# A change to a kernel

A Trainium2 kernel in raw Bass. Each change is traced through the code before it is run; then its result is given, and at the end why.

## The inputs

From the reference program:

~~~python
kernel_name = 'mk_decoder_preln_d1_seqx_r4_8d13db'
~~~

The reference program's inputs, by name, type and shape:

~~~text
x: float32 [1, 2048, 256]
ctx_1024: float32 [1, 1601, 256]
mask_BxS2_ik0: int32 [1, 1601]
L0_attn_Wq: float32 [256, 256]
L0_attn_Wk: float32 [256, 256]
L0_attn_Wv: float32 [256, 256]
L0_xattn_Wq: float32 [256, 256]
L0_xattn_bq: float32 [256]
L0_xattn_Wk: float32 [256, 256]
L0_xattn_bk: float32 [256]
L0_xattn_Wv: float32 [256, 256]
L0_xattn_bv: float32 [256]
L0_ffn_w1: float32 [1024, 256]
L0_ffn_conv_w: float32 [1024, 1, 3]
L0_ffn_conv_b: float32 [1024]
L0_ffn_w2: float32 [256, 1024]
~~~

## The kernel

This version passes the check below. Parts that the changes do not touch are left out, as marked.

~~~python
from contextlib import ExitStack
import numpy as np
import concourse.bass as bass
from concourse import mybir
P = 128
T = 2048
D = 256
TILES = T // P
CH = D // P
S2 = 1601
KT = (S2 + P - 1) // P
LAST = S2 - (KT - 1) * P
H = 16
W = D // H
F = 1024
FT = F // P
BANK = 512
QB = T // BANK
HG = 4
GROUPS = H // HG
EPS = 1e-5
QMAX = 127.0
TINY = 1e-5
ROUND = 12582912.0
# ... lines 25 to 27 left out
C_ROW = MASK_ROW + 3
ROWS = C_ROW + 2
# ... lines 30 to 32 left out
I32 = mybir.dt.int32
# ... lines 34 to 38 left out
class Steps:
    def __init__(self, engine, sem):
        self.engine, self.sem, self.n = engine, sem, 0
# ... lines 42 to 45 left out
    def need(self, n):
        self.engine.wait_ge(self.sem, n)
    def then(self, instruction):
        self.need(self.mark(instruction))
def build(nc, x, ctx_in, mask, wa, wx, bx, w1, w2, cw, cb, cos, sin, out):
    with ExitStack() as whole:
        def sb(stack, name, shape, dt=F32):
            return stack.enter_context(nc.sbuf_tensor(name, shape, dt))
        def ps(stack, name, shape, dt=F32):
            return stack.enter_context(nc.psum_tensor(name, shape, dt))
# ... lines 56 to 61 stand in the diff
        w2q = sb(whole, "w2q", [P, FT, D], BF16)
        wmean = sb(whole, "wmean", [P, 2])
        wmean_inv = sb(whole, "wmean_inv", [P, 2])
        cw_sb = sb(whole, "cw_sb", [P, FT, 3])
        cb_sb = sb(whole, "cb_sb", [P, FT])
        stats = sb(whole, "stats", [P, TILES, 6])
        meanvar = sb(whole, "meanvar", [P, TILES, 2])
# ... lines 69 to 74 stand in the diff
        v_steps = Steps(nc.vector, dve_own)
        p_steps = Steps(nc.gpsimd, pool_own)
        a_steps = Steps(nc.scalar, act_own)
        PER = TILES // QB
        def norm_stats(dve, var_ready, loaded=None):
            for c in range(QB):
                if loaded:
                    dve.wait_ge(loaded[c], 16)
                for t in range(c * PER, (c + 1) * PER):
                    n = v_steps.mark(nc.vector.bn_stats(stats[:, t, :], x_sb[:, t, :]))
                v_steps.need(n)
                for t in range(c * PER, (c + 1) * PER):
                    n = v_steps.mark(nc.vector.bn_aggr(meanvar[:, t, :], stats[:, t, :]))
                v_steps.need(n)
                part = slice(c * PER, (c + 1) * PER)
                nc.vector.tensor_scalar(var_eps[:, part], meanvar[:, part, 1], EPS, None, ALU.add).then_inc(var_ready, 1)
        def norm_root(act, var_ready, std_ready):
            for c in range(QB):
                part = slice(c * PER, (c + 1) * PER)
                act.wait_ge(var_ready, c + 1)
                nc.scalar.activation(std[:, part], var_eps[:, part], ACT.Sqrt).then_inc(std_ready, 1)
        def norm_apply(dve, std_ready, normed, normed_ready):
            for c in range(QB):
                part = slice(c * PER, (c + 1) * PER)
# ... lines 99 to 103 left out
        def transpose_group(pe, src, bank, c, t0):
            for t in range(PER):
                last = nc.tensor.transpose(bank[:, t * P:(t + 1) * P], src[:, t0 + t, c * P:(c + 1) * P], ident[:])
            return last
        with ExitStack() as attn:
# ... lines 109 to 114 left out
            with ExitStack() as st:
                normed = sb(st, "normed1", [P, TILES, D])
                normedT = sb(st, "normedT1", [P, CH, T])
# ... lines 118 to 124 left out
                tp = [ps(st, f"tp1_{i}", [P, BANK]) for i in range(2)]
# ... lines 126 to 128 left out
                x_loaded = [sem(f"x_loaded{c}") for c in range(QB)]
# ... lines 130 to 136 left out
                tp_full = sem("tp1_full")
                tp_copied = sem("tp1_copied")
# ... lines 139 to 147 left out
                def _(sp):
                    for c in range(QB):
                        sp.dma_start(x_sb[:, c * PER:(c + 1) * PER, :],
# ... lines 151 to 156 stand in the diff
                    act.dma_start(w1f[:].rearrange("p (c f) -> p c f", c=CH), w1).then_inc(ffn_loaded, 16)
                    act.dma_start(w2f[:].rearrange("p (c f) -> p c f", c=FT), w2).then_inc(ffn_loaded, 16)
                    act.dma_start(cw_sb[:], cw).then_inc(ffn_loaded, 16)
                    act.dma_start(cb_sb[:], cb).then_inc(ffn_loaded, 16)
                    norm_root(act, var1, std1)
                    def copy_normedT(tb):
                        for c in range(CH):
                            n = tb * CH + c
                            act.wait_ge(tp_full, n + 1)
                            nc.scalar.activation(normedT[:, c, tb * BANK:(tb + 1) * BANK], tp[n % 2][:], ACT.Copy).then_inc(tp_copied, 1)
                    copy_normedT(0)
                    for tb in range(QB):
                        if tb + 1 < QB:
                            copy_normedT(tb + 1)
                        for j in range(2):
                            n = tb * 2 + j
                            act.wait_ge(v_full, n + 1)
                            nc.scalar.activation(v_sb[:, 2 * n:2 * n + 2, :], v_ps[n % 2][:].rearrange("p (t d) -> p t d", t=2),
                                                 ACT.Copy).then_inc(v_copied, 1)
                @block.gpsimd
                def _(pool):
# ... lines 178 to 187 left out
                    for n in range(2 * QB):
                        dst = (qT, kT)[n % 2]
                        cols = slice(n // 2 * BANK, (n // 2 + 1) * BANK)
# ... lines 191 to 253 left out
            with ExitStack() as st:
# ... lines 255 to 271 left out
                x1_done = sem("x1_done")
# ... lines 273 to 335 left out
                def _(act):
                    def exps(i):
                        act.wait_ge(bias_ready, i + 1)
                        if i < 2:
                            act.wait_ge(probs_clear, i + 1)
                        else:
                            act.wait_ge(tp_full, through[i - 2])
                        wide = width(i)
                        nc.scalar.activation(probs[i % 2][:, 0:wide], s_ps[:, 0:wide], ACT.Exp, bias=bias[:, i:i + 1],
                                             scale=SCALE, accum_out=total[:, i:i + 1]).then_inc(probs_ready, 1)
                    exps(0)
                    for i in range(TILES):
                        if i + 1 < TILES:
                            exps(i + 1)
                        for g in own(i, 0):
                            copy_group(act, lambda o, s: nc.scalar.activation(o, s, ACT.Copy), g)
                @block.vector
                def _(dve):
                    def row_max(i):
                        dve.wait_ge(s_full, i + 1)
                        v_steps.then(nc.vector.tensor_reduce(neg_max[:, i:i + 1], s_ps[:, 0:width(i)], AX.X, ALU.max, negate=True))
                        nc.vector.tensor_scalar(bias[:, i:i + 1], neg_max[:, i:i + 1], SCALE, None, ALU.mult).then_inc(bias_ready, 1)
                    def residual(i):
                        dve.wait_ge(probs_ready, i + 1)
                        v_steps.then(nc.vector.reciprocal(total_inv[:, i:i + 1], total[:, i:i + 1]))
# ... lines 361 to 366 stand in the diff
                            row_max(i + 1)
                        if i:
                            residual(i - 1)
                        for g in own(i, 1):
                            copy_group(dve, nc.vector.tensor_copy, g)
                    residual(TILES - 1)
                @block.gpsimd
                def _(pool):
                    for i in range(2):
                        nc.gpsimd.memset(probs[i][:], 0.0).then_inc(probs_clear, 1)
                    for n, (src, dst) in enumerate(((w1f, w1q), (w2f, w2q))):
                        flat = dst[:].rearrange("p a b -> p (a b)")
                        p_steps.then(nc.gpsimd.tensor_scalar(w_round[:], src[:], wmean_inv[:, n:n + 1], 1.0, ALU.mult, ALU.min))
                        p_steps.then(nc.gpsimd.tensor_scalar(w_round[:], w_round[:], -1.0, ROUND, ALU.max, ALU.add))
                        p_steps.then(nc.gpsimd.tensor_scalar(flat, w_round[:], ROUND, None, ALU.subtract))
        with ExitStack() as cross:
            key_feats = sb(cross, "key_feats", [P, H, KT * P], BF16)
# ... lines 384 to 401 stand in the diff
                key_tok = [sb(st, f"key_tok{i}", [P, H, FW], BF16) for i in range(NFK)]
                tp = [ps(st, f"tp3_{i}", [P, BANK]) for i in range(2)]
# ... lines 404 to 412 stand in the diff
                normed2 = sem("normed2_ready")
                tp_full = sem("tp3_full")
                tp_copied = sem("tp3_copied")
                ctx_full = sem("ctx_full")
                q_full = sem("q_full")
                q_ready = sem("q_ready")
# ... lines 419 to 424 left out
                tok_ready = sem("tok_ready")
                kf_full = sem("kf_full")
                kf_copied = sem("kf_copied")
                mask_done = sem("mask_done")
# ... lines 429 to 451 stand in the diff
                            act.wait_ge(kv_read, 2 * s + 1)
                            if s >= NFK:
                                act.wait_ge(kf_full, 2 * (s - NFK + 1))
                            nc.scalar.activation(key_tok[b][0:k, :, 0:W], k_f[0:k, b, :].rearrange("p (h w) -> p h w", h=H),
                                                 ACT.Copy).then_inc(high_ready, 1)
                        if 1 <= s <= KT:
                            k, b = keys_in(s - 1), (s - 1) % NFK
                            act.wait_ge(rest_ready, s)
                            nc.scalar.activation(key_tok[b][0:k, :, W:2 * W], k_rest[0:k, b, :].rearrange("p (h w) -> p h w", h=H),
                                                 ACT.Copy).then_inc(middle_ready, 1)
                        if s >= 2:
                            k, b = keys_in(s - 2), (s - 2) % NFK
                            act.wait_ge(rest2_ready, s - 1)
                            act.wait_ge(middle_ready, s - 1)
                            nc.scalar.activation(key_tok[b][0:k, :, 2 * W:3 * W], k_rest2[0:k, b, :].rearrange("p (h w) -> p h w", h=H),
# ... lines 467 to 480 stand in the diff
                    nc.gpsimd.memset(values_sb[:, :, :, W:W + 1], 1.0)
                    for b in range(NFK):
                        n = p_steps.mark(nc.gpsimd.memset(key_tok[b][:], 0.0))
                    p_steps.need(n)
                    for b in range(NFK):
                        nc.gpsimd.memset(key_tok[b][:, :, C_ROW:ROWS], 1.0).then_inc(mask_done, 1)
                    for s in range(KT + 1):
                        if s < KT:
                            k, b = keys_in(s), s % NFK
                            pool.wait_ge(high_ready, s + 1)
                            nc.gpsimd.tensor_tensor(k_rest[0:k, b, :].rearrange("p (h w) -> p h w", h=H), k_f[0:k, b, :].rearrange("p (h w) -> p h w", h=H),
                                                    key_tok[b][0:k, :, 0:W], ALU.subtract).then_inc(rest_ready, 1)
                        if s:
                            k, b = keys_in(s - 1), (s - 1) % NFK
                            pool.wait_ge(middle_ready, s)
                            nc.gpsimd.tensor_tensor(k_rest2[0:k, b, :].rearrange("p (h w) -> p h w", h=H), k_rest[0:k, b, :].rearrange("p (h w) -> p h w", h=H),
# ... lines 497 to 502 stand in the diff
                    v_steps.then(nc.vector.tensor_tensor(mask_rest[:], mask_f[:], mask_parts[:, :, 0], ALU.subtract))
                    v_steps.then(nc.vector.tensor_copy(mask_parts[:, :, 1], mask_rest[:]))
                    v_steps.then(nc.vector.tensor_tensor(mask_f[:], mask_rest[:], mask_parts[:, :, 1], ALU.subtract))
# ... lines 506 to 511 stand in the diff
                            n = 2 * kt + half
                            dve.wait_ge(kf_full, n + 1)
                            nc.vector.tensor_copy(key_feats[0:ROWS, half * H // 2:(half + 1) * H // 2, kt * P:(kt + 1) * P],
                                                  kf_ps[n % 2][0:ROWS, :, :]).then_inc(kf_copied, 1)
                    for kt in range(KT):
                        k, b = keys_in(kt), kt % NFK
                        dve.wait_ge(kv_full, kt + 1)
                        if kt >= NFK:
                            dve.wait_ge(kf_full, 2 * (kt - NFK + 1))
                        nc.vector.tensor_tensor(k_f[0:k, b, :], kv_ps[kt % 2][0:k, 0:D], bx_sb[0:k, 1, :], ALU.add).then_inc(kv_read, 1)
                        nc.vector.tensor_tensor(values_sb[0:k, kt, :, 0:W], kv_ps[kt % 2][0:k, D:2 * D].rearrange("p (h w) -> p h w", h=H),
                                                bx_sb[0:k, 2, :].rearrange("p (h w) -> p h w", h=H), ALU.add).then_inc(kv_read, 1)
                        nc.vector.tensor_copy(key_tok[b][0:k, :, MASK_ROW:C_ROW],
                                              mask_parts[0:k, kt:kt + 1, :].to_broadcast([k, H, 3])).then_inc(mask_done, 1)
                        if kt >= 3:
# ... lines 527 to 552 stand in the diff
                    for n in range(NCG):
                        a, b = ctx_groups[n // CH]
                        if n >= 2:
                            pe.wait_ge(tp_copied, n - 1)
                        for j in range(a, b):
                            k = keys_in(j)
# ... lines 559 to 566 stand in the diff
                        pe.wait_ge(mask_done, NFK + kt + 1)
                        for half in range(2):
                            n = 2 * kt + half
                            if n >= 2:
                                pe.wait_ge(kf_copied, n - 1)
                            for h in range(H // 2):
                                last = nc.tensor.transpose(kf_ps[n % 2][0:ROWS, h, :], key_tok[b][:, half * H // 2 + h, 0:ROWS], ident_b[:])
                            last.then_inc(kf_full, 1)
                    for kt in range(KT):
# ... lines 576 to 578 left out
                        for c in range(CH):
                            last = nc.tensor.matmul(kv_ps[kt % 2][0:k, :], ctxT[:, c, kt * P:kt * P + k],
                                                    wx_sb[:, c, 1:3, :].rearrange("p a d -> p (a d)"), start=c == 0, stop=c == CH - 1)
                        last.then_inc(kv_full, 1)
                        if kt >= 3:
# ... lines 584 to 605 stand in the diff
QT = BANK // P
ROUNDS = QB * GROUPS
STEPS = KT
CHUNKS = 4
NMAX = QT * HG * CHUNKS
OUT_STEP = 2
# ... lines 612 to 614 left out
LEAD = OUT_STEP + 1
# ... lines 616 to 623 left out
class Step:
    def __init__(self, qb, s):
        self.static = isinstance(qb, int)
        self.n = qb * BLOCK_STEPS + s
        self.k = s % STEPS
        self.round = qb * GROUPS + s // STEPS
# ... lines 630 to 633 left out
    def block(self, ahead):
        return self.qb + (self.over + ahead) // GROUPS
    def event(self, what):
        place = {"out": 0, "feats0": 1, "feats1": 2, "max": 3}[what] + PRO_EVENTS - 1
        missing = 0
        if self.static:
            missing = 2 * max(0, self.round - (ROUNDS - 2)) + max(0, self.round - (ROUNDS - 1))
            if what == "max" and self.round >= ROUNDS - 2:
                missing += 2
        return self.round * 4 + place - missing
# ... lines 644 to 651 left out
def cross_attention(nc, x_sb, key_feats, values_sb, q_all, ident, ident_b, sb, ps, sem, v_steps, p_steps):
    with ExitStack() as st:
# ... lines 654 to 672 left out
        tok_ready = sem("q_tok_ready")
# ... lines 674 to 690 left out
        block = st.enter_context(nc.Block())
        @block.gpsimd
        def _(pool):
            p_steps.then(nc.gpsimd.memset(q_tok[:], 1.0))
# ... lines 695 to 697 left out
            def split(t0, g, count):
                src = q_all[:, bass.ds(t0, QT), g * HG * W:(g + 1) * HG * W].rearrange("p t (h w) -> p t h w", h=HG)
                rest = q_rest[:].rearrange("p t (h w) -> p t h w", h=HG)
                rest2 = q_rest2[:].rearrange("p t (h w) -> p t h w", h=HG)
# ... lines 702 to 708 stand in the diff
                hold(parts_ready, count * 4 + 1)
                nc.gpsimd.tensor_tensor(rest, src, part(0), ALU.subtract).then_inc(parts_ready, 1)
                again(1, 0)
                again(2, 0)
                hold(parts_ready, count * 4 + 2)
                nc.gpsimd.tensor_copy(part(3), rest).then_inc(parts_ready, 1)
                hold(parts_ready, count * 4 + 3)
                nc.gpsimd.tensor_tensor(rest2, rest, part(3), ALU.subtract).then_inc(parts_ready, 1)
                again(4, 3)
                hold(parts_ready, count * 4 + 4)
                nc.gpsimd.tensor_copy(part(5), rest2).then_inc(tok_ready, 1)
# ... lines 720 to 726 left out
        def _(sp):
            def place(g, count):
                sp.wait_ge(max_rows_ready, count + 1)
                for j in range(2):
                    sp.dma_start(q_feats[g][C_ROW + j:C_ROW + j + 1, :, :], max_rows[j * HG:(j + 1) * HG, :]).then_inc(max_placed, 16)
            place(0, 0)
            def step(s):
                if s.k == MAX_STEP and s.has(1):
                    place((s.g + 1) % GROUPS, s.round + 1)
            run_steps(sp, step)
        @block.scalar
        def _(act):
# ... lines 739 to 777 left out
        def _(dve):
            dve.sem_inc(max_read, CREDIT)
            def maxes(js, base):
                for j in js:
                    c = chunk(j % CHUNKS)
                    h, t = j // (CHUNKS * QT), j // CHUNKS % QT
                    dve.wait_ge(max_mm, base + j + 1)
                    nc.vector.tensor_reduce(part_max[:, t * HG + h, j % CHUNKS:j % CHUNKS + 1], m_ps[j % 2][:, 0:c.stop - c.start], AX.X,
                                            ALU.max).then_inc(max_read, 1)
            def finish_max(count):
                dve.wait_ge(max_read, (count + 1) * NMAX + CREDIT)
                nc.vector.tensor_reduce(neg_max[:], part_max[:].rearrange("p (t h) c -> p t h c", t=QT), AX.X, ALU.max, negate=True).then_inc(neg_ready, 1)
# ... lines 790 to 792 left out
                nc.vector.tensor_tensor(neg_rest[:], neg_max[:], max_tok[:, :, 0, :], ALU.subtract).then_inc(neg_ready, 1)
                dve.wait_ge(neg_ready, count * 3 + 3)
                nc.vector.tensor_copy(max_tok[:, :, 1, :], neg_rest[:]).then_inc(max_tok_ready, 1)
            def residual(t0, g, count, event):
                view = misc[:].rearrange("p (t h w) -> p t h w", t=QT, h=HG)
                dve.wait_ge(misc_full, event + 1)
                nc.vector.reciprocal(total_inv[:], view[:, :, :, W]).then_inc(total_ready, 1)
                dve.wait_ge(total_ready, count + 1)
                nc.vector.tensor_tensor(normal[:], view[:, :, :, 0:W], total_inv[:].rearrange("p t (h a) -> p t h a", a=1).to_broadcast([P, QT, HG, W]),
                                        ALU.mult).then_inc(misc_free, 1)
                dve.wait_ge(misc_free, event + 2)
                heads = x_sb[:, bass.ds(t0, QT), g * HG * W:(g + 1) * HG * W]
                nc.vector.tensor_tensor(heads, heads, normal[:].rearrange("p t h w -> p t (h w)"), ALU.add).then_inc(x2_ready, 1)
            maxes(range(NMAX), 0)
            finish_max(0)
            for k in range(FINISH_STEP + 1, STEPS):
                maxes(max_work(k)[1], NMAX)
            def step(s):
                if s.k == OUT_STEP and not (s.static and s.round == 0):
                    residual(s.block(-1) * QT, (s.g - 1) % GROUPS, s.round - 1, s.event("out"))
                ahead, js = max_work(s.k)
                if s.has(ahead):
                    maxes(js, (s.round + ahead) * NMAX)
                if s.k == FINISH_STEP and s.has(1):
                    finish_max(s.round + 1)
            run_steps(dve, step)
            residual((QB - 1) * QT, GROUPS - 1, ROUNDS - 1, FINAL_EVENT)
        @block.tensor
        def _(pe):
            pe.sem_inc(values_done, CREDIT)
            def feats(g, r, count, event):
                pe.wait_ge(tok_ready, (count + 1) * 4)
                pe.wait_ge(misc_free, event + 1)
                for h in range(2):
                    for t in range(QT):
                        last = nc.tensor.transpose(misc_b[0:C_ROW, (h * QT + t) * P:(h * QT + t + 1) * P], q_tok[:, t, 2 * r + h, 0:C_ROW], ident_b[:])
                last.then_inc(misc_full, 1)
                if r:
                    pe.wait_ge(misc_full, event + 1)
                    pe.sem_inc(tok_used, 1)
            def max_rows_up(count, event):
                pe.wait_ge(max_tok_ready, count + 1)
                pe.wait_ge(misc_free, event + 1)
                for t in range(QT):
                    last = nc.tensor.transpose(misc_b[0:2 * HG, t * P:(t + 1) * P], max_tok[:, t, :, :].rearrange("p j h -> p (j h)"), ident_b[:])
                last.then_inc(misc_full, 1)
            def maxes(js, g, base):
                for j in js:
                    c = chunk(j % CHUNKS)
                    h, t = j // (CHUNKS * QT), j // CHUNKS % QT
                    pe.wait_ge(max_read, base + j + 1)
                    nc.tensor.matmul(m_ps[j % 2][:, 0:c.stop - c.start], q_feats[g][0:C_ROW, h, t * P:(t + 1) * P],
                                     key_feats[0:C_ROW, g * HG + h, c], start=True, stop=True).then_inc(max_mm, 1)
            def outs(count, event):
                pe.wait_ge(out_copied, count + 2)
                pe.wait_ge(misc_free, event + 1)
                for t in range(QT):
                    last = nc.tensor.transpose(misc[:, t * P:(t + 1) * P], outT[:, t * P:(t + 1) * P], ident[:])
# ... lines 851 to 861 left out
            def scores(s, j):
                keys = keys_in(s.k)
                pe.wait_ge(exps_done, s.n * 2 + j + 1)
                for i in range(2):
                    h = 2 * j + i
                    last = nc.tensor.matmul(s_ps[j][0:keys, i, :], key_feats[0:ROWS, s.g * HG + h, s.k * P:s.k * P + keys],
                                            q_feats[s.g][0:ROWS, h, :], start=True, stop=True)
                last.then_inc(scores_ready, 1)
            def values(g, k, n, count):
# ... lines 871 to 874 left out
                for h in range(HG):
                    last = nc.tensor.matmul(o_ps[h * 32:(h + 1) * 32, :], values_sb[0:keys, k, g * HG + h, :],
                                            probs[(2 * (g * STEPS + k) + h // 2) % 4][0:keys, h % 2, :],
                                            start=k == 0, stop=k == STEPS - 1, tile_position=(0, h * 32))
                last.then_inc(values_done, 1)
            def step(s):
                if s.k == 0:
                    pe.wait_ge(max_placed, (s.round + 1) * 32)
                ahead, js = max_work(s.k)
                js = list(js) if s.has(ahead) else []
                if js and s.k == FINISH_STEP + 1:
                    pe.wait_ge(misc_free, s.event("feats1") + 2)
                g, base = (s.g + ahead) % GROUPS, (s.round + ahead) * NMAX
# ... lines 888 to 894 stand in the diff
                    r = s.k - FEATS_STEP
                    feats((s.g + 2) % GROUPS, r, s.round + 2, s.event(f"feats{r}"))
                if s.k == MAX_STEP and s.has(1):
                    max_rows_up(s.round + 1, s.event("max"))
                if s.k:
# ... lines 900 to 906 stand in the diff
FINAL_EVENT = PRO_EVENTS - 1 + 4 * ROUNDS - 5
def feed_forward(nc, x_sb, out, ident, ident_b, w1q, w2q, wmean, cw_sb, cb_sb, meanvar, rstd, std, sb, ps, sem, v_steps,
                 norm_stats, norm_root):
    PER = TILES // QB
    HALF = T // 2
    with ExitStack() as ffn:
        act_out = sb(ffn, "act_out", [P, FT, T])
# ... lines 914 to 927 left out
        def transpose_tiles(bank, src, t0):
            for t in range(PER):
                last = nc.tensor.transpose(bank[:, t * P:(t + 1) * P], src[:, t0 + t, :], ident[:])
            return last
        with ExitStack() as st:
            normed = sb(st, "normed5", [P, TILES, D])
            levels = sb(st, "levels", [P, TILES, D], BF16)
            raw_peak = sb(st, "raw_peak", [P, TILES])
            tp = [ps(st, f"tp5_{i}", [P, BANK]) for i in range(4)]
# ... lines 937 to 939 left out
            levels_ready = sem("levels_ready")
# ... lines 941 to 966 left out
            def _(act):
                norm_root(act, var3, std3)
                for n in range(QB):
                    act.wait_ge(tp_full, n + 1)
                    nc.scalar.activation(scale_bc[:, n * BANK:(n + 1) * BANK], tp[n][:], ACT.Copy).then_inc(tp_copied, 1)
                for n in range(2 * CH):
                    act.wait_ge(tp_full, QB + n + 1)
                    half, c = n // CH, n % CH
                    nc.scalar.activation(levelsT[:, c, half * HALF:(half + 1) * HALF], lt[n][:], ACT.Copy).then_inc(tp_copied, 1)
            @block.tensor
            def _(pe):
                pe.wait_ge(spread_ready, 1)
                for n in range(QB):
                    transpose_tiles(tp[n], spread, n * PER).then_inc(tp_full, 1)
                for n in range(2 * CH):
                    half, c = n // CH, n % CH
                    pe.wait_ge(levels_ready, TILES // 2 * (half + 1))
                    for t in range(TILES // 2):
                        last = nc.tensor.transpose(lt[n][:, t * P:(t + 1) * P], levels[:, half * TILES // 2 + t, c * P:(c + 1) * P], ident_b[:])
                    last.then_inc(tp_full, 1)
# ... lines 987 to 1003 left out
            def _(pe):
                for f in range(FT):
                    if f >= 2:
                        pe.wait_ge(h_copied, f - 1)
                    for tb in range(QB):
                        for c in range(CH):
                            last = nc.tensor.matmul(h_ps[f % 2][:, tb * BANK:(tb + 1) * BANK], w1q[:, c, f * P:(f + 1) * P],
                                                    levelsT[:, c, tb * BANK:(tb + 1) * BANK], start=c == 0, stop=c == CH - 1)
                    last.then_inc(h_full, 1)
# ... lines 1013 to 1039 left out
            def _(pool):
                for i in range(2):
                    nc.gpsimd.memset(hidden[i][:, 0:1], 0.0).then_inc(edges, 1)
                    nc.gpsimd.memset(hidden[i][:, T + 1:T + 2], 0.0).then_inc(edges, 1)
                for f in range(FT):
                    pool.wait_ge(h_copied, f + 1)
                    mid = hidden[f % 2][:, 1:T + 1]
                    nc.gpsimd.tensor_tensor(mid, mid, scale_bc[:], ALU.mult).then_inc(h_scaled, 1)
# ... lines 1048 to 1065 left out
        with ExitStack() as st:
            levels2 = sb(st, "levels2", [P, FT, T], BF16)
# ... lines 1068 to 1082 left out
            def _(pe):
                for n in range(QB):
                    for t in range(PER):
                        cols = slice((n * PER + t) * P, (n * PER + t + 1) * P)
                        last = nc.tensor.transpose(t_ps[:, cols], biggest[:, cols], ident[:])
# ... lines 1088 to 1090 left out
                for n in range(QB):
                    transpose_tiles(t_ps[:, n * BANK:(n + 1) * BANK], spread, n * PER).then_inc(tp_full, 1)
                for n in range(TILES // 2):
                    pe.wait_ge(levels_ready, FT * (n // 4 + 1))
                    if n >= 4:
                        pe.wait_ge(y_read, 2 * (n - 3))
                    for t in range(2):
                        tile = 2 * n + t
                        for f in range(FT):
                            last = nc.tensor.matmul(y_ps[n % 4][:, t * D:(t + 1) * D], levels2[:, f, tile * P:(tile + 1) * P], w2q[:, f, :],
                                                    start=f == 0, stop=f == FT - 1)
                    last.then_inc(y_full, 1)
            @block.scalar
            def _(act):
                for n in range(QB):
                    act.wait_ge(tp_full, n + 2)
                    nc.scalar.activation(scale_bc[:, n * BANK:(n + 1) * BANK], t_ps[:, n * BANK:(n + 1) * BANK], ACT.Copy).then_inc(tp_copied, 1)
                for n in range(2 * FT):
                    part = act_out[:, n % FT, n // FT * HALF:(n // FT + 1) * HALF]
                    act.wait_ge(scaled, n + 1)
                    nc.scalar.activation(part, part, ACT.Copy, bias=ROUND).then_inc(rounded, 1)
            @block.gpsimd
            def _(pool):
# ... lines 1114 to 1120 stand in the diff
                nc.vector.tensor_reduce(raw_peak[:], t_ps[:].rearrange("p (t f) -> p t f", f=P), AX.X, ALU.max).then_inc(peaks_read, 1)
                dve.wait_ge(peaks_read, 1)
                scales(raw_peak[:], 1)
                spread_rows(quant, spread_ready)
                for n in range(2 * FT):
                    cols = slice(n // FT * HALF, (n // FT + 1) * HALF)
                    dve.wait_ge(tp_copied, 2 * (n // FT + 1))
                    nc.vector.tensor_tensor(act_out[:, n % FT, cols], act_out[:, n % FT, cols], scale_bc[:, cols], ALU.mult).then_inc(scaled, 1)
                for tile in range(TILES):
                    dve.wait_ge(y_full, tile // 2 + 1)
                    nc.vector.scalar_tensor_tensor(x_sb[:, tile, :], y_ps[tile // 2 % 4][:, tile % 2 * D:(tile % 2 + 1) * D], dequant[:, tile:tile + 1],
                                                   x_sb[:, tile, :], ALU.mult, ALU.add).then_inc(y_read, 1)
            @block.sync
            def _(sp):
                for c in range(QB):
                    sp.wait_ge(y_read, PER * (c + 1))
                    sp.dma_start(out[c * BANK:(c + 1) * BANK, :].rearrange("(t p) d -> p t d", p=P), x_sb[:, c * PER:(c + 1) * PER, :]).then_inc(stored, 16)
                sp.wait_ge(stored, 16 * QB)
# ... lines 1139 to 1180 left out
~~~

## The check

Each version is built for the chip and then run in the instruction-level simulator with its race detector on. The run must end, and the outputs must be finite and agree with the reference within bounds. A version can fail by a data race, a semaphore race, a deadlock, NaN or inf, wrong values, a read of memory that it has not written, or a refusal by the build. The simulator fills memory that was never written with NaN and refuses most reads of bytes that still belong to an earlier tile.

## Change 1, to the kernel above

~~~diff
--- before.py
+++ after.py
@@ -56,6 +56,10 @@
         def sem(name):
             return whole.enter_context(nc.semaphore(name))
         x_sb = sb(whole, "x_sb", [P, TILES, D])
+        ctx_sb = sb(whole, "ctx_sb", [P, KT, D])
+        wx_sb = sb(whole, "wx_sb", [P, CH, 3, D])
+        bx_sb = sb(whole, "bx_sb", [P, 3, D])
+        mask_i = sb(whole, "mask_i", [P, KT], I32)
         ident = sb(whole, "ident", [P, P])
         ident_b = sb(whole, "ident_b", [P, P], BF16)
         w1q = sb(whole, "w1q", [P, CH, F], BF16)
@@ -69,6 +73,9 @@
         var_eps = sb(whole, "var_eps", [P, TILES])
         std = sb(whole, "std", [P, TILES])
         rstd = sb(whole, "rstd", [P, TILES])
+        mask_loaded = sem("mask_loaded")
+        ctx_loaded = sem("ctx_loaded")
+        wx_loaded = sem("wx_loaded")
         dve_own = sem("dve_own")
         pool_own = sem("pool_own")
         act_own = sem("act_own")
@@ -151,6 +158,11 @@
                                      x[c * BANK:(c + 1) * BANK, :].rearrange("(t p) d -> p t d", p=P)).then_inc(x_loaded[c], 16)
                     sp.dma_start(cos_sb[:], cos).then_inc(table_loaded, 16)
                     sp.dma_start(sin_sb[:], sin).then_inc(table_loaded, 16)
+                    sp.dma_start(ctx_sb[:, 0:KT - 1, :], ctx_in[0:(KT - 1) * P, :].rearrange("(t p) d -> p t d", p=P)).then_inc(ctx_loaded, 16)
+                    sp.dma_start(ctx_sb[0:LAST, KT - 1, :], ctx_in[(KT - 1) * P:S2, :]).then_inc(ctx_loaded, 16)
+                    sp.dma_start(wx_sb[:], wx).then_inc(wx_loaded, 16)
+                    sp.dma_start(bx_sb[:], bx).then_inc(wx_loaded, 16)
+                    sp.dma_start(mask_i[:], mask).then_inc(mask_loaded, 16)
                 @block.scalar
                 def _(act):
                     act.dma_start(wa_sb[:], wa).then_inc(wa_loaded, 16)
@@ -361,6 +373,9 @@
                         dve.wait_ge(pv_done, through[i])
                         nc.vector.scalar_tensor_tensor(x_sb[:, i, :], o_ps[i % 2][:, 0:D], total_inv[:, i:i + 1], x_sb[:, i, :],
                                                        ALU.mult, ALU.add).then_inc(x1_done, 1)
+                        dve.wait_ge(x1_done, i + 1)
+                        v_steps.then(nc.vector.bn_stats(stats[:, i, :], x_sb[:, i, :]))
+                        nc.vector.bn_aggr(meanvar[:, i, :], stats[:, i, :])
                     row_max(0)
                     for i in range(TILES):
                         if i + 1 < TILES:
@@ -384,18 +399,14 @@
             values_sb = sb(cross, "values_sb", [P, KT, H, 2 * W])
             q_all = sb(cross, "q_all", [P, TILES, D])
             with ExitStack() as st:
-                normed = sb(st, "normed2", [P, PER, D])
-                normedT = sb(st, "normedT2", [P, CH, BANK])
-                ctx_sb = sb(st, "ctx_sb", [P, KT, D])
+                normed = [sb(st, f"normed2_{i}", [P, PER, D]) for i in range(2)]
+                normedT = [sb(st, f"normedT2_{i}", [P, CH, BANK]) for i in range(2)]
                 ctxT = sb(st, "ctxT", [P, CH, KT * P])
-                wx_sb = sb(st, "wx_sb", [P, CH, 3, D])
-                bx_sb = sb(st, "bx_sb", [P, 3, D])
                 bq_scaled = sb(st, "bq_scaled", [P, D])
-                mask_i = sb(st, "mask_i", [P, KT], I32)
                 mask_f = sb(st, "mask_f", [P, KT])
                 mask_rest = sb(st, "mask_rest", [P, KT])
                 mask_parts = sb(st, "mask_parts", [P, KT, 3], BF16)
-                NFK = 5
+                NFK = 4
                 k_f = sb(st, "k_f", [P, NFK, D])
                 k_rest = sb(st, "k_rest", [P, NFK, D])
                 k_rest2 = sb(st, "k_rest2", [P, NFK, D])
@@ -404,9 +415,6 @@
                 q_ps = [ps(st, f"q_ps{i}", [P, BANK]) for i in range(2)]
                 kv_ps = [ps(st, f"kv_ps{i}", [P, BANK]) for i in range(2)]
                 kf_ps = [ps(st, f"kf_ps{i}", [P, H // 2, P], BF16) for i in range(2)]
-                mask_loaded = sem("mask_loaded")
-                ctx_loaded = sem("ctx_loaded")
-                wx_loaded = sem("wx_loaded")
                 bq_ready = sem("bq_ready")
                 var2 = sem("var2_ready")
                 std2 = sem("std2_ready")
@@ -429,23 +437,25 @@
                 block = st.enter_context(nc.Block())
                 ctx_groups = [(a, min(a + 4, KT)) for a in range(0, KT, 4)]
                 NCG = len(ctx_groups) * CH
-                @block.sync
-                def _(sp):
-                    sp.dma_start(ctx_sb[:, 0:KT - 1, :], ctx_in[0:(KT - 1) * P, :].rearrange("(t p) d -> p t d", p=P)).then_inc(ctx_loaded, 16)
-                    sp.dma_start(ctx_sb[0:LAST, KT - 1, :], ctx_in[(KT - 1) * P:S2, :]).then_inc(ctx_loaded, 16)
-                    sp.dma_start(mask_i[:], mask).then_inc(mask_loaded, 16)
                 def copy_ctx(n):
                     a, b = ctx_groups[n // CH]
                     cols = slice(a * P, min(b * P, S2))
                     return ctxT[:, n % CH, cols], tp[n % 2][:, 0:cols.stop - cols.start]
                 @block.scalar
                 def _(act):
-                    act.dma_start(wx_sb[:], wx).then_inc(wx_loaded, 16)
-                    act.dma_start(bx_sb[:], bx).then_inc(wx_loaded, 16)
+                    act.wait_ge(var2, 1)
+                    nc.scalar.activation(std[:], var_eps[:], ACT.Sqrt).then_inc(std2, 1)
                     for n in range(NCG):
                         act.wait_ge(tp_full, n + 1)
                         o, s = copy_ctx(n)
                         nc.scalar.activation(o, s, ACT.Copy).then_inc(tp_copied, 1)
+                    for tb in range(QB):
+                        for c in range(CH):
+                            n = NCG + tb * CH + c
+                            act.wait_ge(tp_full, n + 1)
+                            if tb >= 2:
+                                act.wait_ge(q_full, 2 * (tb - 1))
+                            nc.scalar.activation(normedT[tb % 2][:, c, :], tp[n % 2][:], ACT.Copy).then_inc(tp_copied, 1)
                     for s in range(KT + 2):
                         if s < KT:
                             k, b = keys_in(s), s % NFK
@@ -467,14 +477,6 @@
                                                  ACT.Copy).then_inc(tok_ready, 1)
                             nc.scalar.activation(key_tok[b][0:k, :, 3 * W:5 * W], key_tok[b][0:k, :, 0:2 * W], ACT.Copy).then_inc(tok_ready, 1)
                             nc.scalar.activation(key_tok[b][0:k, :, 5 * W:6 * W], key_tok[b][0:k, :, 0:W], ACT.Copy).then_inc(tok_ready, 1)
-                    norm_root(act, var2, std2)
-                    for tb in range(QB):
-                        for c in range(CH):
-                            n = NCG + tb * CH + c
-                            act.wait_ge(tp_full, n + 1)
-                            if tb:
-                                act.wait_ge(q_full, 2 * tb)
-                            nc.scalar.activation(normedT[:, c, :], tp[n % 2][:], ACT.Copy).then_inc(tp_copied, 1)
                 @block.gpsimd
                 def _(pool):
                     p_steps.then(nc.gpsimd.memset(values_sb[:, :, :, W:2 * W], 0.0))
@@ -497,6 +499,7 @@
                                                     key_tok[b][0:k, :, W:2 * W], ALU.subtract).then_inc(rest2_ready, 1)
                 @block.vector
                 def _(dve):
+                    nc.vector.tensor_scalar(var_eps[:], meanvar[:, :, 1], EPS, None, ALU.add).then_inc(var2, 1)
                     dve.wait_ge(mask_loaded, 16)
                     v_steps.then(nc.vector.tensor_scalar(mask_f[:], mask_i[:], 1.0, 10000.0, ALU.subtract, ALU.mult))
                     v_steps.then(nc.vector.tensor_copy(mask_parts[:, :, 0], mask_f[:]))
@@ -506,6 +509,23 @@
                     v_steps.then(nc.vector.tensor_copy(mask_parts[:, :, 2], mask_f[:]))
                     dve.wait_ge(wx_loaded, 32)
                     nc.vector.tensor_scalar(bq_scaled[:], bx_sb[:, 0, :], W ** -0.5, None, ALU.mult).then_inc(bq_ready, 1)
+                    dve.wait_ge(std2, 1)
+                    v_steps.then(nc.vector.reciprocal(rstd[:], std[:]))
+                    dve.wait_ge(bq_ready, 1)
+                    for tb in range(QB + 1):
+                        if tb < QB:
+                            if tb >= 2:
+                                dve.wait_ge(tp_full, NCG + (tb - 1) * CH)
+                            for t in range(PER):
+                                tt = tb * PER + t
+                                nc.vector.tensor_scalar(normed[tb % 2][:, t, :], x_sb[:, tt, :], meanvar[:, tt, 0:1], rstd[:, tt:tt + 1],
+                                                        ALU.subtract, ALU.mult).then_inc(normed2, 1)
+                        for j in range(2 if tb else 0):
+                            n = 2 * (tb - 1) + j
+                            dve.wait_ge(q_full, n + 1)
+                            for t in range(2):
+                                nc.vector.scalar_tensor_tensor(q_all[:, 2 * n + t, :], q_ps[n % 2][:, t * D:(t + 1) * D], W ** -0.5, bq_scaled[:],
+                                                               ALU.mult, ALU.add).then_inc(q_ready, 1)
                     dve.wait_ge(mask_done, NFK)
                     def copy_feats(kt):
                         for half in range(2):
@@ -527,26 +547,6 @@
                             copy_feats(kt - 3)
                     for kt in range(KT - 3, KT):
                         copy_feats(kt)
-                    norm_stats(dve, var2)
-                    for tb in range(QB):
-                        part = slice(tb * PER, (tb + 1) * PER)
-                        dve.wait_ge(std2, tb + 1)
-                        v_steps.then(nc.vector.reciprocal(rstd[:, part], std[:, part]))
-                        if tb:
-                            dve.wait_ge(tp_full, NCG + tb * CH)
-                        for t in range(PER):
-                            tt = tb * PER + t
-                            nc.vector.tensor_scalar(normed[:, t, :], x_sb[:, tt, :], meanvar[:, tt, 0:1], rstd[:, tt:tt + 1],
-                                                    ALU.subtract, ALU.mult).then_inc(normed2, 1)
-                        for j in range(2):
-                            n = 2 * tb + j
-                            if n == 0:
-                                v_steps.need(v_steps.n)
-                                dve.wait_ge(bq_ready, 1)
-                            dve.wait_ge(q_full, n + 1)
-                            for t in range(2):
-                                nc.vector.scalar_tensor_tensor(q_all[:, 2 * n + t, :], q_ps[n % 2][:, t * D:(t + 1) * D], W ** -0.5, bq_scaled[:],
-                                                               ALU.mult, ALU.add).then_inc(q_ready, 1)
                 @block.tensor
                 def _(pe):
                     pe.wait_ge(ctx_loaded, 32)
@@ -559,8 +559,27 @@
                             last = nc.tensor.transpose(tp[n % 2][:, (j - a) * P:(j - a) * P + k], ctx_sb[0:k, j, n % CH * P:(n % CH + 1) * P],
                                                        ident[0:k, 0:k])
                         last.then_inc(tp_full, 1)
-                    pe.wait_ge(tp_copied, NCG)
                     pe.wait_ge(wx_loaded, 32)
+                    def queries_up(tb):
+                        pe.wait_ge(normed2, PER * (tb + 1))
+                        for c in range(CH):
+                            n = NCG + tb * CH + c
+                            pe.wait_ge(tp_copied, n - 1)
+                            transpose_group(pe, normed[tb % 2], tp[n % 2], c, 0).then_inc(tp_full, 1)
+                    queries_up(0)
+                    for tb in range(QB):
+                        if tb + 1 < QB:
+                            queries_up(tb + 1)
+                        pe.wait_ge(tp_copied, NCG + CH * (tb + 1))
+                        for j in range(2):
+                            n = 2 * tb + j
+                            if n >= 2:
+                                pe.wait_ge(q_ready, 2 * (n - 1))
+                            for t in range(2):
+                                for c in range(CH):
+                                    last = nc.tensor.matmul(q_ps[n % 2][:, t * D:(t + 1) * D], normedT[tb % 2][:, c, (2 * j + t) * P:(2 * j + t + 1) * P],
+                                                            wx_sb[:, c, 0, :], start=c == 0, stop=c == CH - 1)
+                            last.then_inc(q_full, 1)
                     def feats(kt):
                         b = kt % NFK
                         pe.wait_ge(tok_ready, 3 * (kt + 1))
@@ -584,22 +603,6 @@
                             feats(kt - 3)
                     for kt in range(KT - 3, KT):
                         feats(kt)
-                    for tb in range(QB):
-                        pe.wait_ge(normed2, PER * (tb + 1))
-                        for c in range(CH):
-                            n = NCG + tb * CH + c
-                            pe.wait_ge(tp_copied, n - 1)
-                            transpose_group(pe, normed, tp[n % 2], c, 0).then_inc(tp_full, 1)
-                        pe.wait_ge(tp_copied, NCG + CH * (tb + 1))
-                        for j in range(2):
-                            n = 2 * tb + j
-                            if n >= 2:
-                                pe.wait_ge(q_ready, 2 * (n - 1))
-                            for t in range(2):
-                                for c in range(CH):
-                                    last = nc.tensor.matmul(q_ps[n % 2][:, t * D:(t + 1) * D], normedT[:, c, (2 * j + t) * P:(2 * j + t + 1) * P],
-                                                            wx_sb[:, c, 0, :], start=c == 0, stop=c == CH - 1)
-                            last.then_inc(q_full, 1)
             cross_attention(nc, x_sb, key_feats, values_sb, q_all, ident, ident_b, sb, ps, sem, v_steps, p_steps)
         feed_forward(nc, x_sb, out, ident, ident_b, w1q, w2q, wmean, cw_sb, cb_sb, meanvar, rstd, std, sb, ps, sem, v_steps,
                      norm_stats, norm_root)
@@ -702,7 +705,7 @@
                 def part(n):
                     return q_tok[:, :, :, n * W:(n + 1) * W]
                 def again(n, m):
-                    nc.gpsimd.tensor_copy(part(n).rearrange("p t h w -> p (t h) w"), part(m).rearrange("p t h w -> p (t h) w")).then_inc(tok_ready, 1)
+                    nc.gpsimd.tensor_scalar(part(n).rearrange("p t h w -> p (t h) w"), part(m).rearrange("p t h w -> p (t h) w"), 1.0, 0.0, ALU.mult, ALU.add).then_inc(tok_ready, 1)
                 if not isinstance(count, int) or count:
                     hold(tok_used, count)
                 nc.gpsimd.tensor_copy(part(0), src).then_inc(parts_ready, 1)
@@ -888,7 +891,7 @@
                 scores(s, 0)
                 maxes(js[0:1], g, base)
                 scores(s, 1)
-                maxes(js[1:2], g, base)
+                maxes(js[1:3], g, base)
                 if s.k == OUT_STEP and not (s.static and s.round == 0):
                     outs(s.round - 1, s.event("out"))
                 if s.k in (FEATS_STEP, FEATS_STEP + 1) and s.has(2):
@@ -900,7 +903,7 @@
                     values(s.g, s.k - 1, s.n - 1, s.round)
                 elif not (s.static and s.round == 0):
                     values((s.g - 1) % GROUPS, STEPS - 1, s.n - 1, s.round - 1)
-                maxes(js[2:], g, base)
+                maxes(js[3:], g, base)
             run_steps(pe, step)
             values(GROUPS - 1, STEPS - 1, ROUNDS * STEPS - 1, ROUNDS - 1)
             outs(ROUNDS - 1, FINAL_EVENT)
@@ -1114,7 +1117,7 @@
                 for n in range(2 * FT):
                     cols = slice(n // FT * HALF, (n // FT + 1) * HALF)
                     pool.wait_ge(rounded, n + 1)
-                    nc.gpsimd.tensor_scalar(levels2[:, n % FT, cols], act_out[:, n % FT, cols], ROUND, None, ALU.subtract).then_inc(levels_ready, 1)
+                    nc.gpsimd.tensor_scalar(levels2[:, n % FT, cols], act_out[:, n % FT, cols], 1.0, -ROUND, ALU.mult, ALU.add).then_inc(levels_ready, 1)
             @block.vector
             def _(dve):
                 dve.wait_ge(tp_full, 1)
~~~

### Trace

1. The hunks, in order.
 - `ctx_sb`, `wx_sb`, `bx_sb`, `mask_i` and the semaphores `mask_loaded`, `ctx_loaded`, `wx_loaded` move to `whole`.
 - Their five DMAs go to the sync queue of the first attention block.
 - `residual` in attention gains `bn_stats`/`bn_aggr` on `x_sb[:, i, :]`.
 - `normed`/`normedT` become two slots each; `NFK` goes 5 to 4.
 - ACT, DVE and PE do the query projection before the key loop instead of after it.
 - `again` and `levels2` change from a copy or subtract to `tensor_scalar` mult/add.
 - The PE step of `cross_attention` slices `js[1:3]` and `js[3:]` in place of `js[1:2]` and `js[2:]`.

2. Space. KT = 13, LAST = 65. The moved buffers take 13312 + 6144 + 3072 + 52 = 22580 bytes per partition, now live in every phase. The cross phase adds 8192 for the second slots and gives back 3072 plus one `key_tok` slot. The other phases' totals cannot be formed from the printed lines.

3. Loads. Are the moved bytes written before being read? `ctx_loaded` gets two increments of 16 and PE waits 32; `wx_loaded` gets two and both readers wait 32; `mask_loaded` is waited at 16. Each total needs every DMA on that semaphore, so partial counts cannot pass. The last ctx tile is read only at `0:k` with k = 65, the rows loaded. Closed.

4. The new statistics. `dve.wait_ge(x1_done, i + 1)` follows the write of tile i, and `v_steps.then` waits for `bn_stats` before `bn_aggr`. The last `bn_aggr` has no increment, and the next block's first DVE instruction reads `meanvar[:, :, 1]`. Does anything order them? The block boundary lies between. The old code relied on such a boundary for data: GpSimd reads `wmean_inv`, written on DVE in the block before, with no wait on DVE. The block boundary here orders `meanvar` as well as `wmean_inv`. Closed.

5. Query pipeline. There are 4 ctx groups, so NCG = 8.
 - `queries_up(0)`: n = 8 waits `tp_copied` 7, meaning copy 6, the last user of `tp[0]`; n = 9 waits 8.
 - tb = 0 then calls `queries_up(1)`, needing `normed2` 8. DVE at tb = 1 writes `normed[1]` before it waits for `q_full` 1, so there is no cycle.
 - DVE at tb = 2 waits `tp_full` 10, the end of transposes 8 and 9, before refilling `normed[0]`.
 - ACT at tb = 2 waits `q_full` 2, the end of the matmuls on `normedT[0]`.
 - Last: PE n = 6 and 7 wait `q_ready` 10 and 12, supplied by DVE's drains of n = 4 and 5 at its tb = 3; DVE's tb = 4 drains 6 and 7.
 The removed `pe.wait_ge(tp_copied, NCG)` is covered by the wait for 16 at tb = 3, ahead of every kv matmul. `bq_ready` and `std2` are waited before use.

6. Key loop with four slots. DVE at kt = 4 waits `kf_full` 2, which is `feats(0)`. PE issues `feats(0)` at kt = 3, after kv(3). It needs `tok_ready` 3, which ACT gives at s = 2, where only k tile 2 is required. ACT at s = 4 also waits `kf_full` 2. At kt = 12 slot 0 is reused behind `kf_full` 18, `feats(8)`, its previous user. DVE still waits `mask_done` 4 before the loop, so the memsets come first. Four slots suffice for a lag of three.

7. GpSimd arithmetic. `again` multiplies by 1.0 and adds 0.0, exact in fp32 for bf16 inputs. `levels2` adds `-ROUND`, the same as the subtraction. Both operands are in SBUF.

8. The PE slice. `maxes` on PE waits `pe.wait_ge(max_read, base + j + 1)`. DVE primes `max_read` with `CREDIT` and adds 1 per reduction. There are two banks, `m_ps[j % 2]`: matmul j needs the read of j - 2, a count of base + j - 1 + CREDIT reductions included. For the wait to guard the bank, CREDIT cannot exceed 2, though its definition is in the left-out lines. So PE can be at most two maxima ahead of DVE.

9. Does the third maximum before `outs` meet a DVE that is not reading? At `s.k == OUT_STEP` = 2 with round 1 or later, DVE's order is `residual(...)` first, then `maxes(js, ...)`. `residual` starts with `dve.wait_ge(misc_full, event + 1)` for `s.event("out")`, and that increment belongs to PE's `outs` in the same step. PE's new order is `scores(s, 0)`, js[0], `scores(s, 1)`, js[1], js[2], then `outs`.

10. Numbers, with js[0] = a. After step 1 DVE has read everything below a, so `max_read` is base + a + 2. js[0] waits base + a + 1 and js[1] waits base + a + 2: both pass. js[2] waits base + a + 3, which needs DVE's reduction of js[0]. DVE is held in `residual` for `misc_full`, and `outs` stands behind js[2] on PE's queue. The Trainium skill states that MATMULs start and complete in program order on PE, so `outs`, itself PE transposes behind that wait, cannot overtake. The cycle is closed: PE waits for DVE and DVE for PE. The old slice issued exactly two before `outs`, within the credit.

11. Does step 2 have three entries? `max_work` is left out. NMAX = 4·4·4 = 64 maxima are spread over 13 steps, about five each, and the code has a remainder slice even after three. A list of two or fewer at step 2 would avoid the cycle, but nothing printed shows one. Round 0 escapes, since the static round 0 skips both `residual` and `outs`; round 1 still has a next round, so `s.has(ahead)` should hold.

12. Weighing. The preparation, key loop and arithmetic close. The deciding place is js[2] ahead of `outs` at OUT_STEP: on every schedule, with three or more entries there, PE and DVE would stop in round 1. The forecast is a deadlock, with the left-out `max_work` as the remaining doubt.

Verdict before the run: it deadlocks (chance of passing: 20 in 100).

### Result

The version deadlocked.

~~~text
DeadlockException: Deadlock detected!
simulate(): machine quiescent with 9 timeline(s) still parked — deadlock:
  Core 0: PE waits for DVE, DVE waits for PE.
  The program has branches, so an instruction said to be still to come may never run.
  Core 0: PE is stuck at I-6324 (Matmult, kernel.py:847): max_read (Sem161) is 149 and must be >= 150. DVE I-3925 (TensorReduce, kernel.py:788) adds 1 on each pass of its loop, and DVE is stuck in that loop at I-4183; 423 more instructions would add to it.
  Core 0: DVE is stuck at I-4183 (Reciprocal, kernel.py:802): misc_full (Sem165) is 8 and must be >= 9. PE I-6010 (Matmult, kernel.py:831) adds 1 on each pass of its loop, and PE is stuck in that loop at I-6324; 26 more instructions would add to it.
  Core 0: PL is stuck at I-2335 (EventSemaphore, just before kernel.py:711): q_tok_used (Sem155) is 3 and must be >= 4. PE I-6065 (EventSemaphore, just before kernel.py:879) adds 1 on each pass of its loop, and PE is stuck in that loop at I-6324; 5 more instructions would add to it.
  Core 0: SP is stuck at I-2484 (DMACopy, kernel.py:734): max_rows_ready (Sem163) is 2 and must be >= 3. ACT I-2715 (EventSemaphore, just before kernel.py:770) adds 1 on each pass of its loop, and ACT is stuck in that loop at I-2770; 6 more instructions
~~~

## Trying a fix

Steps 9 and 10 found it. PE, at line 847 with `max_read` 149 of 150, is js[2]; DVE, at line 802 with `misc_full` 8 of 9, is `residual` awaiting `outs`. The PL and SP waits follow; the message is cut after SP. Only `js[1:3]` before `outs` needs mending.

~~~diff
--- before.py
+++ after.py
@@ -892,7 +892,8 @@
                 maxes(js[0:1], g, base)
                 scores(s, 1)
-                maxes(js[1:3], g, base)
+                maxes(js[1:2], g, base)
                 if s.k == OUT_STEP and not (s.static and s.round == 0):
                     outs(s.round - 1, s.event("out"))
+                maxes(js[2:3], g, base)
                 if s.k in (FEATS_STEP, FEATS_STEP + 1) and s.has(2):
                     r = s.k - FEATS_STEP
~~~

PE now issues `outs` after two maxima, which the credit covers, so `residual` gets its `misc_full` and DVE then reduces js[0], freeing js[2]. In steps without `outs` the order stays as changed, and `js[3:]` still follows, so no maximum is lost or repeated. No buffer or count changes. What could remain is a fault the deadlock hid, in the later rounds or in the feed-forward; a pass is expected. Chance of passing: 88 in 100.

The patched version passed the check.

The run confirms that two maxima may go ahead of `outs`, and that nothing else in the change fails the check; the patched version was not run on a chip. The patch cures the fault. It gives up the third maximum ahead of `outs`, in steps that issue `outs`. That `residual` is freed because "the credit covers" two maxima rests on the left-out `CREDIT`, which the forecast states as settled.

## Why change 1 failed

PE may run ahead of DVE's reductions only by the credit on `m_ps`, and DVE returns none while it stands in `residual`. The stop with three maxima ahead of `outs` and the pass with two put that credit at two. The old `js[1:2]` kept within it.

A chip would hang as well: both waits are unsatisfiable in the code, and the Trainium skill's page on debugging hangs lists unsatisfiable semaphore waits as a cause.

The trace in hindsight. The forecast was right. Steps 9 and 10 decided it, and they hold: with base 128 and a = 19 the formulas of step 10 give the reported figures.

Among the points that rested on left-out lines were the value of `CREDIT`, which step 8 bounded at 2 and step 10 used as 2, and the list length from `max_work` in step 11. The reported stop fits both: a credit of 2 and at least three entries at that step. Step 12 expected the stop in round 1: SP's wait rules out a later round, and `residual` is skipped in round 0. The moved loads, query pipeline and four-slot key loop were not faulted, and the patched version keeps them.

To carry over. When a change issues more work ahead of another instruction on one engine's queue, compare the number issued with the credit on the buffers, and check whether the consumer must first pass a wait that only the later instruction meets.
